# A change to a kernel

A Trainium2 kernel in raw Bass. Each change is traced through the code before it is run; then its result is given, and at the end why.

## The inputs

The reference program's inputs, by name, type and shape:

~~~text
L0_attn_x: float32 [2, 1024, 128]
L0_attn_Wq: float32 [512, 128]
L0_attn_Wk: float32 [512, 128]
L0_attn_Wv: float32 [1024, 128]
L0_attn_Wa: float32 [1024, 128]
L0_attn_ba: float32 [1024]
L0_attn_Wb: float32 [8, 128]
L0_attn_bb: float32 [8]
L0_attn_Wg: float32 [1024, 128]
L0_attn_Wo: float32 [128, 1024]
L0_attn_qc_w: float32 [512, 1, 4]
L0_attn_qc_b: float32 [512]
L0_attn_kc_w: float32 [512, 1, 4]
L0_attn_kc_b: float32 [512]
L0_attn_vc_w: float32 [1024, 1, 4]
L0_attn_vc_b: float32 [1024]
L0_attn_ln_w: float32 [128]
L0_attn_ln_b: float32 [128]
L0_ffn_router_w: float32 [8, 128]
L0_ffn_w1: float32 [128, 1536]
L0_ffn_w2: float32 [1536, 128]
L1_attn_w_kv_down: float32 [128, 128]
L1_attn_w_kv_up: float32 [128, 2048]
L1_attn_w_q: float32 [128, 1024]
L1_attn_w_out: float32 [1024, 128]
L1_ffn_W_router: float32 [128, 8]
L1_ffn_b_router: float32 [8]
L1_ffn_W1: float32 [8, 128, 512]
L1_ffn_b1: float32 [8, 512]
L1_ffn_W2: float32 [8, 512, 128]
L1_ffn_b2: float32 [8, 128]
~~~

## The kernel

This version passes the check below. Parts that the changes do not touch are left out, as marked.

~~~python
from contextlib import ExitStack
import concourse.bass as bass
from concourse import mybir
F32 = mybir.dt.float32
BF16 = mybir.dt.bfloat16
ALU = mybir.AluOpType
ACT = mybir.ActivationFunctionType
AX = mybir.AxisListType
P = 128
B, T, C = 2, 1024, 128
NT = B * T // P
H, DK, DV, TAPS = 8, 64, 128, 4
G = H * DK // P
TS = 64
NS = T // TS
CH = 16
NC = TS // CH
BK = 4
NB = CH // BK
# ... lines 20 to 25 left out
        self.order = list(dict.fromkeys(name.split(".")[0] for name in self.names))
# ... lines 27 to 31 left out
        return vector, sum((item in self.by_vector) == vector for item in filled)
class Chain:
    def __init__(self, engine, semaphore):
        self.engine, self.semaphore, self.count = engine, semaphore, 0
# ... lines 36 to 39 left out
def stage_end(nc, sems):
    numbers = sorted(s.num for s in sems)
    first = [n for n in numbers if n - 1 not in numbers]
    last = [n for n in numbers if n + 1 not in numbers]
    for lo, hi in zip(first, last):
        nc.gpsimd.sem_clear(range(lo, hi + 1))
    nc.all_engine_barrier()
# ... lines 47 to 90 left out
def delta_attention(nc, cst, ps, d, res):
    with ExitStack() as ctx:
        def sb(name, shape, dt=F32):
            return ctx.enter_context(nc.sbuf_tensor(name, shape, dt))
        def sem(name):
            return ctx.enter_context(nc.semaphore(name))
        HB = H * B
        NBLK = TS // BK
        N = B * TS
        HALF = 4 * N
# ... lines 101 to 137 left out
                def _(pool):
                    nc.gpsimd.memset(xT[:, :, 0:PAD], 0.0)
                    nc.gpsimd.memset(xT[:, :, PAD + T:], 0.0)
                    nc.gpsimd.memset(res[:, 0, :], 0.0)
                    make_constants(nc, pool, cst_made, cst)
# ... lines 143 to 168 left out
        last = sb("last", [P, 2, H, DK])
# ... lines 170 to 180 left out
        yT = sb("yT", [C, N])
# ... lines 182 to 189 left out
        every = list(S.values()) + [dve_chain, pool_chain]
# ... lines 191 to 381 left out
        def pool_prepare(pool, ring, f, nx, part, ends_before=0):
# ... lines 383 to 469 left out
        def act_k_rows(act, cc, b, pairs, base=B):
# ... lines 471 to 479 left out
        def act_decays(act, cc, b, base=B):
# ... lines 481 to 484 left out
            nc.scalar.copy(decay[:, B * (cc % 2) + b, :, :], ps[:, 4, :].rearrange("p (g v) -> p g v", g=G)).then_inc(
                S["f_kept"], 1)
        def dve_masks(dve, cc, b, base=B):
# ... lines 488 to 493 left out
            mm.then_inc(S["g_kept"], 1)
            nc.vector.tensor_tensor(qkm[:, B * (cc % 2) + b, :], ps[:, 5, QK_AT:QK_AT + P], cst["causal_head"][:, :],
                                    ALU.mult).then_inc(S["q_kept"], 1)
        GM_AT = [0, 96, 160]
# ... lines 498 to 500 left out
            def _(pe):
                for item in only_pre.names:
                    pe_item(pe, only_pre, 0, 0, item, 0, 0)
                pe.wait_ge(S["copied"], 16)
                for b in range(B):
                    pe_products(pe, 0, b, 0)
                    pe_decays(pe, 0, b, 0)
            @block.scalar
            def _(act):
                for item in only_pre.order:
                    act_item(act, only_pre, 0, 0, item)
                for b in range(B):
                    act_k_rows(act, 0, b, range(G), 0)
                    act_decays(act, 0, b, 0)
            @block.gpsimd
            def _(pool):
                nc.gpsimd.memset(o[:, 1, :, :, :], 0.0)
                pool_prepare(pool, only_pre, 0, 0, "near")
                pool.wait_ge(S["d_done"], 1)
                pool_ends(pool, 0, 0)
                pool.wait_ge(S["last_done"], B)
                pool_prepare(pool, only_pre, 0, 0, 0)
                pool_prepare(pool, only_pre, 0, 0, 1)
            @block.vector
            def _(dve):
                ch = Chain(dve, dve_chain)
                for slot in range(17):
                    dve_slot(dve, ch, only_pre, 0, 0, slot, 0)
                    if slot == 7:
                        scan(ch, nc.vector.tensor_tensor, 0, 0)
                for b in range(B):
                    dve_masks(dve, 0, b, 0)
        stage_end(nc, every)
        with nc.Fori(0, NS // 2) as it:
# ... lines 535 to 537 left out
            with nc.Block() as block:
                @block.tensor
                def _(pe):
# ... lines 541 to 546 left out
                    def start(cc, b):
# ... lines 548 to 556 left out
                        for g in range(G):
                            for half in halves_of_v:
                                mm = pe.matmul(zo[half, :, g, :], lhsT=state[:, b, g, half],
                                               rhs=kq[:, f, b, c, :, :, g, :, :].rearrange("p q i h s -> p (q i) (h s)"),
                                               start=False, stop=(g == G - 1), skip_group_check=True)
                        mm.then_inc(z_ready[b], 1)
                    def turn(cc, b, i):
                        pe.wait_ge(w_ready[b], NB * cc + i + 1)
                        if i < NB - 1:
                            pe.transpose(ps[0:BK * H, 2 + b, 0:P], w[:, b, i, :, :].rearrange("p h s -> p (h s)"),
                                         cst["ident"][:, :]).then_inc(wt_ready[b], 1)
                        else:
                            pe.transpose(ps[:, 2 + b, P:2 * P], w[:, b, :, :, :].rearrange("p i h s -> p (i h s)"),
                                         cst["ident"][:, :]).then_inc(wt_ready[b], 1)
                    def take_off(cc, b, i):
# ... lines 572 to 575 left out
                        lo = BK * H * (i + 1)
                        for half in halves_of_v:
                            mm = pe.matmul(ps[half, b, lo:P], lhsT=wtb[:, b, half], rhs=gm[:, n % 4, i, lo:P], start=False,
                                           stop=True, skip_group_check=True)
                        mm.then_inc(z_ready[b], 1)
                    def finish(cc, b):
# ... lines 582 to 589 left out
                        for g in range(G):
                            mm = pe.matmul(ps[:, 4, g * P:(g + 1) * P], lhsT=kfull[:, n % 4, g, :], rhs=wtf[:, b, :],
                                           start=True, stop=True, skip_group_check=True)
                        mm.then_inc(p_ready[b], 1)
# ... lines 594 to 596 left out
                        pe.matmul(ps[:, b, P:2 * P], lhsT=wtf[:, b, :], rhs=qkm[:, n % 4, :], start=False, stop=True,
                                  skip_group_check=True).then_inc(o_ready[b], 1)
# ... lines 599 to 650 left out
                def _(act):
                    def keep(cc, b, i):
                        act.wait_ge(wt_ready[b], NB * cc + i + 1)
                        if i < NB - 1:
                            nc.scalar.copy(wtb[:, b, :], ps[0:BK * H, 2 + b, 0:P]).then_inc(wt_kept[b], 1)
                        else:
                            if cc >= 1:
                                act.wait_ge(o_ready[b], cc)
                            nc.scalar.copy(wtf[:, b, :], ps[:, 2 + b, P:2 * P]).then_inc(wt_kept[b], 1)
# ... lines 660 to 740 left out
            def _(pe):
                for item in only_post.names:
                    pe_item(pe, only_post, 0, 1, item, 0, NS - 1)
            @block.scalar
            def _(act):
                for item in only_post.order:
                    act_item(act, only_post, 0, 1, item)
            @block.gpsimd
            def _(pool):
                ch = Chain(pool, pool_chain)
                pool_rstd(pool, ch, only_post, 0)
                pool_gate(pool, ch, only_post, 0)
            @block.vector
            def _(dve):
                ch = Chain(dve, dve_chain)
                for slot in range(16):
                    dve_slot(dve, ch, only_post, 0, 1, slot, NS - 1)
def layer_norm(nc, ctx, cst, ps, res, xT, name, loads=(), arrived=(), out=None):
    GT = 4
    groups = range(NT // GT)
    with ExitStack() as own:
        def sb(n, shape, dt=F32):
            return own.enter_context(nc.sbuf_tensor(f"{name}_{n}", shape, dt))
        total, mean, var, std = (sb(n, [P, NT]) for n in ("total", "mean", "var", "std"))
        sq = sb("sq", [P, NT, C])
        centred, squared, summed, rooted, done, turned, stored, chain = (
            ctx.enter_context(nc.semaphore(f"{name}_{n}")) for n in
# ... lines 768 to 771 left out
        with nc.Block() as block:
            @block.sync
            def _(sp):
                for semaphore, pairs in loads:
                    for dst, src in pairs:
                        sp.dma_start(dst, src).then_inc(semaphore, 16)
                for semaphore, transfers in arrived:
                    sp.wait_ge(semaphore, 16 * transfers)
                if out is not None:
                    for g in groups:
                        sp.wait_ge(done, g + 1)
                        sp.dma_start(of(out, g), of(res, g)).then_inc(stored, 16)
                    sp.wait_ge(stored, 16 * len(groups))
            @block.vector
            def _(dve):
# ... lines 787 to 792 left out
                for g in groups:
                    dve.wait_ge(squared, g + 1)
                    nc.vector.tensor_reduce(of(var, g), of(sq, g), axis=AX.X, op=ALU.add).then_inc(summed, 1)
# ... lines 796 to 801 left out
            def _(act):
# ... lines 803 to 805 left out
                for g in groups:
                    act.wait_ge(summed, g + 1)
                    nc.scalar.activation(of(std, g), of(var, g), ACT.Sqrt, bias=cst["eps"][:, 0:1], scale=1.0 / C).then_inc(
                        rooted, 1)
                if xT is not None:
                    for g in groups:
                        act.wait_ge(turned, g + 1)
                        nc.scalar.copy(xT[:, g * GT * P:(g + 1) * GT * P], ps[:, g, :])
            @block.tensor
            def _(pe):
                if xT is not None:
                    for g in groups:
                        pe.wait_ge(done, g + 1)
                        for t in range(GT):
                            mm = pe.transpose(ps[:, g, t * P:(t + 1) * P], res[:, GT * g + t, :], cst["ident"][:, :])
                        mm.then_inc(turned, 1)
NE = 8
TOP = 2
def route(nc, ctx, cst, ps, xT, wr, bias, comb, name):
    with ExitStack() as own:
        def sb(n, shape):
            return own.enter_context(nc.sbuf_tensor(f"{name}_{n}", shape, F32))
        score, shifted, part = sb("score", [P, NT, NE]), sb("shifted", [P, NT, NE]), sb("part", [P, NT, NE])
        above, equal = sb("above", [P, NT, NE, NE]), sb("equal", [P, NT, NE, NE])
        rank, total = sb("rank", [P, NT, NE]), sb("total", [P, NT])
        logits, scored, shift_done, exp_done, chain = (ctx.enter_context(nc.semaphore(f"{name}_{n}")) for n in
# ... lines 832 to 834 left out
        with nc.Block() as block:
            @block.tensor
            def _(pe):
                for n in range(NT):
                    mm = pe.matmul(out[:, n, :], lhsT=xT[:, n * P:(n + 1) * P], rhs=wr[:, :], start=True, stop=True,
                                   skip_group_check=True)
                mm.then_inc(logits, 1)
            @block.scalar
            def _(act):
                if bias is None:
                    act.wait_ge(logits, 1)
                    nc.scalar.activation(score[:, :, :], out, ACT.Sigmoid).then_inc(scored, 1)
                else:
                    act.wait_ge(shift_done, 1)
                    nc.scalar.activation(part[:, :, :], shifted[:, :, :], ACT.Exp).then_inc(exp_done, 1)
            @block.vector
            def _(dve):
# ... lines 852 to 863 left out
                mine = score[:, :, :].unsqueeze(3).to_broadcast(square)
# ... lines 865 to 871 left out
                if bias is not None:
                    dve.wait_ge(exp_done, 1)
# ... lines 874 to 880 left out
def experts(nc, ctx, cst, ps, xT, res, comb, w1, w2, widths, b1, b2, name):
    tiles = [w // P for w in widths]
    first = [sum(tiles[:e]) for e in range(NE + 1)]
    most = max(tiles)
    QT = 4
    PASSES = 2
    with ExitStack() as own:
        def sb(n, shape):
            return own.enter_context(nc.sbuf_tensor(f"{name}_{n}", shape, F32))
# ... lines 890 to 894 left out
        sems = {n: ctx.enter_context(nc.semaphore(f"{name}_{n}")) for n in
                "up rect_a rect_v relu_done kept_v down added start turned turned_kept bias_done chain".split()}
        total = first[NE]
        squared = b1 is None
        with nc.Fori(0, NT // QT // PASSES) as it:
            def part(s):
# ... lines 901 to 906 left out
            with nc.Block() as block:
                @block.tensor
                def _(pe):
# ... lines 910 to 918 left out
                    def down(E):
# ... lines 920 to 927 left out
                        for t in range(QT):
                            for j in range(tiles[e]):
                                mm = pe.matmul(ps[:, 4 + e % 2, t * P:(t + 1) * P], lhsT=hT[:, e % 2, j, t * P:(t + 1) * P],
                                               rhs=w2[:, first[e] + j, :], start=(j == 0), stop=(j == tiles[e] - 1),
                                               skip_group_check=True)
                        mm.then_inc(sems["down"], 1)
                    def bias(s):
                        pe.wait_ge(sems["start"], 1)
                        for t in range(QT):
                            mm = pe.transpose(ps[0:NE, 6, t * P:(t + 1) * P], now[:, s, t, :], cst["ident"][:, :])
                        mm.then_inc(sems["turned"], 1)
                        pe.wait_ge(sems["turned_kept"], s + 1)
                        for t in range(QT):
                            mm = pe.matmul(ps[:, 7, t * P:(t + 1) * P], lhsT=nowT[:, t, :], rhs=b2[:, :], start=True, stop=True,
                                           skip_group_check=True)
                        mm.then_inc(sems["bias_done"], 1)
# ... lines 944 to 955 left out
                def _(act):
                    for E in range(PASSES * NE):
                        e = E % NE
                        if e == 0 and not squared:
                            act.wait_ge(sems["turned"], E // NE + 1)
                            nc.scalar.copy(nowT[:, :, :], ps[0:NE, 6, :].rearrange("p (t e) -> p t e", t=QT)).then_inc(
                                sems["turned_kept"], 1)
                        for m, M in hidden(E):
# ... lines 964 to 968 left out
                            elif m % 2 == 0:
# ... lines 970 to 972 left out
                                nc.scalar.activation(place(e, m), ps[:, m % 4, :], ACT.Relu, bias=b1[:, m:m + 1]).then_inc(
                                    sems["rect_a"], 1)
                @block.vector
                def _(dve):
# ... lines 977 to 992 left out
                    def begin(s):
                        mine = res[:, bass.ts(part(s), QT), :]
                        if squared:
                            ch.step(nc.vector.tensor_copy(acc[:, :, :], mine))
                        else:
                            dve.wait_ge(sems["bias_done"], s + 1)
                            ch.step(nc.vector.tensor_tensor(acc[:, :, :], mine, ps[:, 7, :].rearrange("p (t c) -> p t c", t=QT),
                                                            ALU.add))
                    nc.vector.tensor_copy(now[:, :, :, :], comb[:, bass.ts(it, PASSES * QT), :].rearrange(
# ... lines 1002 to 1005 left out
                    for E in range(PASSES * NE):
# ... lines 1007 to 1011 left out
                            dve.wait_ge(sems["added"], QT * E)
                        for t in range(QT):
                            nc.vector.scalar_tensor_tensor(out=acc[:, t, :], in0=ps[:, 4 + e % 2, t * P:(t + 1) * P],
                                                           scalar=now[:, s, t, e:e + 1], in1=acc[:, t, :], op0=ALU.mult,
                                                           op1=ALU.add).then_inc(sems["added"], 1)
                        if e == NE - 1:
                            dve.wait_ge(sems["added"], QT * (E + 1))
                            ch.step(nc.vector.tensor_copy(res[:, bass.ts(part(s), QT), :], acc[:, :, :]))
                            if s + 1 < PASSES:
                                begin(s + 1)
            stage_end(nc, list(sems.values()))
# ... lines 1023 to 1277 stand in the diff
        @block.sync
        def _(sp):
            for semaphore, pairs in loads:
                for dst, src in pairs:
                    sp.dma_start(dst, src).then_inc(semaphore, 16)
        @block.tensor
# ... lines 1284 to 1291 stand in the diff
        def _(dve):
            for m in range(NT // 4):
                dve.wait_ge(out_done, m + 1)
                part = res[:, 4 * m:4 * m + 4, :]
                nc.vector.tensor_tensor(part, part, ps[:, m, :].rearrange("p (t c) -> p t c", t=4), ALU.add)
F0_WIDTHS = [128] * 4 + [256] * 4
F1_WIDTHS = [512] * NE
def program(nc, d, out):
    with ExitStack() as ctx:
        def sb(name, shape, dt=F32):
            return ctx.enter_context(nc.sbuf_tensor(name, shape, dt))
        ps = ctx.enter_context(nc.psum_tensor("ps", [P, 8, 512], F32))
        cst = {"ident": sb("ident", [P, P]), "centre": sb("centre", [P, P]), "mean_col": sb("mean_col", [P, 1]), "minus_half": sb("minus_half", [P, H]),
               "head_sum": sb("head_sum", [P, 2, P]), "same_head": sb("same_head", [P, P]), "eps": sb("eps", [P, 1]),
               "pair_rows": sb("pair_rows", [P, G]), "lower": sb("lower", [P, NE, NE]),
               "causal_head": sb("causal_head", [P, P]), "above_diag": sb("above_diag", [P, P], BF16),
               "ident16": sb("ident16", [P, P], BF16)}
        stream = sb("stream", [P, 1 + NT, C])
        res = stream[:, 1:, :]
        delta_attention(nc, cst, ps, d, stream)
        xT = sb("xTn", [C, B * T])
# ... lines 1313 to 1319 stand in the diff
            ff = sum(F0_WIDTHS)
            w1, w2, wr = (own.enter_context(nc.sbuf_tensor(n, shape, F32)) for n, shape in
# ... lines 1322 to 1328 stand in the diff
        layer_norm(nc, ctx, cst, ps, res, xT, "n1", arrived=[(attention_loaded, 4)])
        yT = sb("b_yT", [P, NP, B * T])
        softmax_attention(nc, ctx, cst, ps, (wdown, wq, wkv), xT, yT)
        ff = sum(F1_WIDTHS)
        w1, w2, wr = sb("f1_w1", [C, ff]), sb("f1_w2", [P, ff // P, C]), sb("f1_wr", [C, NE])
        b1, b2, br = sb("f1_b1", [P, ff // P]), sb("f1_b2", [NE, C]), sb("f1_br", [P, NE])
        f1_pairs = [(wr[:, :], d["f1_wr"]), (br[:, :], d["f1_br"].partition_broadcast(P)),
                    (w1[:, :].rearrange("c (e f) -> c e f", e=NE), d["f1_w1"]), (w2[:, :, :], d["f1_w2"]),
                    (b1[:, :], d["f1_b1"]), (b2[:, :], d["f1_b2"])]
        project_out(nc, ctx, ps, wout, yT, res, [(f1_loaded, f1_pairs)])
# ... lines 1339 to 1342 left out
def lay_out(i):
# ... lines 1344 to 1347 left out
    chan = lambda v, n: v.reshape(n, P).T
    taps = np.concatenate([a[pre + n + "_w"][:, 0, :] for n in ("qc", "kc", "vc")], 0).T
    rows = lambda w: w.reshape(-1, P, C).transpose(1, 0, 2)
    return {
        "xT": x.transpose(2, 0, 1), "x_tok": x.reshape(B, NT, TS, C).transpose(0, 2, 1, 3).reshape(P, NT, C),
        "WqT": a[pre + "Wq"].T, "WkT": a[pre + "Wk"].T, "WvT": a[pre + "Wv"].T, "WaT": a[pre + "Wa"].T,
        "WgT": a[pre + "Wg"].T, "WbT": a[pre + "Wb"].T,
# ... lines 1355 to 1374 left out
~~~

## The check

Each version is built for the chip and then run in the instruction-level simulator with its race detector on. The run must end, and the outputs must be finite and agree with the reference within bounds. A version can fail by a data race, a semaphore race, a deadlock, NaN or inf, wrong values, a read of memory that it has not written, or a refusal by the build. The simulator fills memory that was never written with NaN and refuses most reads of bytes that still belong to an earlier tile.

## Change 1, to the kernel above

~~~diff
--- before.py
+++ after.py
@@ -1023,255 +1023,244 @@
 AH, AD = 16, 64
 NP = AH // 2
 TT = T // P
+GP = 4
 def softmax_attention(nc, ctx, cst, ps, weights, xT, yT):
+    HD = AH * AD
+    wdown, wq, wkv = weights
     with ExitStack() as own:
         def sb(n, shape, dt=F32):
             return own.enter_context(nc.sbuf_tensor("b_" + n, shape, dt))
         def sem(n):
             return ctx.enter_context(nc.semaphore("b_" + n))
-        HD = AH * AD
-        wdown, wq, wkv = weights
         latT = sb("latT", [P, B * T])
-        pair_w = sb("pair_w", [P, 2, 3, P])
-        qT, kT = sb("qT", [P, 2, B * T]), sb("kT", [P, 2, B * T])
-        v = sb("v", [P, 2, NT, P])
-        prob = sb("prob", [P, 2, T])
-        probT = sb("probT", [P, 4, TT, P])
-        nmax, total, inv = sb("nmax", [P, 4]), sb("total", [P, 4, 2]), sb("inv", [P, 4, 2])
-        spread = sb("spread", [P, 2, 2, AD])
-        recipT = sb("recipT", [P, 2, P])
+        kT = sb("kT", [P, GP, B * T])
+        v = sb("v", [P, GP, B * TT, P])
+        prob = (sb("prob_long", [P, 2, T]), sb("prob_short", [P, 2, T // 2]))
+        probT = (sb("probT_long", [P, 2 * TT + 1, P]), sb("probT_short", [P, TT + 1, P]))
+        nmax, total, inv = sb("nmax", [P, 8]), sb("total", [P, 4, 2]), sb("inv", [P, 2, 2, AD])
         x_row = xT[:, :].rearrange("c (n b t) -> c b n t", b=B, t=TS)
-        y_row = yT[:, :, :].rearrange("c m (n b t) -> c m b n t", b=B, t=TS)
-        lat_kept, lat_done = sem("lat_kept"), sem("lat_done")
-        names = ("picked piece_done piece_kept_a piece_kept_v s_done max_done exp_done pt_done pt_kept_v pt_kept_a "
-                 "recip_done spread_done o_done recip_kept y_done")
-        sems = {n: sem(n) for n in names.split()}
-        PIECES = [(kind, m) for kind in ("q", "k", "v") for m in range(4)]
-        def project(pe, bank, f, piece):
-            kind, m = piece
-            if kind == "q":
-                return pe.matmul(bank, lhsT=pair_w[:, f, 0, :], rhs=x_row[:, m // 2, 8 * (m % 2):8 * (m % 2) + 8, :],
-                                 start=True, stop=True)
-            if kind == "k":
-                return pe.matmul(bank, lhsT=pair_w[:, f, 1, :], rhs=latT[:, m * 512:(m + 1) * 512], start=True, stop=True)
-            for t in range(4):
-                n = 4 * m + t
-                mm = pe.matmul(bank[:, t * P:(t + 1) * P], lhsT=latT[:, n * P:(n + 1) * P], rhs=pair_w[:, f, 2, :],
-                               start=True, stop=True, skip_group_check=True)
-            return mm
-        def keep_qk(bank, f, piece):
-            kind, m = piece
-            if kind == "q":
-                return nc.scalar.mul(qT[:, f, m * 512:(m + 1) * 512], bank, AD ** -0.5)
-            return nc.scalar.copy(kT[:, f, m * 512:(m + 1) * 512], bank)
-        def keep_v(bank, f, piece):
-            m = piece[1]
-            return nc.vector.tensor_copy(v[:, f, 4 * m:4 * m + 4, :], bank.rearrange("p (t c) -> p t c", t=4))
-        def pick(hp, f):
-            for j, (w, at) in enumerate(((wq, 0), (wkv, 0), (wkv, HD))):
-                nc.gpsimd.tensor_copy(pair_w[:, f, j, :], w[:, bass.ds(hp * P + at, P)] if not isinstance(hp, int) else
-                                      w[:, hp * P + at:hp * P + at + P]).then_inc(sems["picked"], 1)
-        with nc.Block() as block:
-            @block.gpsimd
-            def _(pool):
-                nc.gpsimd.memset(wq[:, HD:], 0.0)
-                nc.gpsimd.memset(wkv[:, 2 * HD:], 0.0)
-                pick(0, 0)
-            @block.tensor
-            def _(pe):
-                for m in range(4):
-                    pe.matmul(ps[:, m, :], lhsT=wdown[:, :], rhs=x_row[:, m // 2, 8 * (m % 2):8 * (m % 2) + 8, :], start=True,
-                              stop=True).then_inc(lat_done, 1)
-                pe.wait_ge(sems["picked"], 3)
-                for n, piece in enumerate(PIECES):
-                    if n == 4:
-                        pe.wait_ge(lat_kept, 4)
-                    if n >= 8:
-                        pe.wait_ge(sems["piece_kept_a"], n - 7)
-                    project(pe, ps[:, (n + 4) % 8, :], 0, piece).then_inc(sems["piece_done"], 1)
-            @block.scalar
-            def _(act):
-                for m in range(4):
-                    act.wait_ge(lat_done, m + 1)
-                    nc.scalar.copy(latT[:, m * 512:(m + 1) * 512], ps[:, m, :]).then_inc(lat_kept, 1)
-                for n, piece in enumerate(PIECES[:8]):
-                    act.wait_ge(sems["piece_done"], n + 1)
-                    keep_qk(ps[:, (n + 4) % 8, :], 0, piece).then_inc(sems["piece_kept_a"], 1)
-            @block.vector
-            def _(dve):
-                for n, piece in list(enumerate(PIECES))[8:]:
-                    dve.wait_ge(sems["piece_done"], n + 1)
-                    keep_v(ps[:, (n + 4) % 8, :], 0, piece)
-        stage_end(nc, list(sems.values()))
+        lat_done, lat_kept, piece_done, piece_kept_a, piece_kept_v = (sem(n) for n in (
+            "lat_done", "lat_kept", "piece_done", "piece_kept_a", "piece_kept_v"))
+        s_done, max_done, exp_done, recip_done, t_done, t_kept_a, t_kept_v, o_done, y_done = (sem(n) for n in (
+            "s_done", "max_done", "exp_done", "recip_done", "t_done", "t_kept_a", "t_kept_v", "o_done", "y_done"))
+        every = [lat_done, lat_kept, piece_done, piece_kept_a, piece_kept_v, s_done, max_done, exp_done, recip_done,
+                 t_done, t_kept_a, t_kept_v, o_done, y_done]
         order = [i for k in range(TT // 2) for i in (TT - 1 - k, k)]
-        pairs = [(f, b, i) for f in range(2) for b in range(B) for i in order]
-        W = len(pairs)
-        U = 2 * W
-        UF = U // 2
-        at_step = {f * UF + 2 + 2 * n: (f, n) for f in range(2) for n in range(len(PIECES))}
-        def tiles(u):
-            return pairs[u // 2][2] + 1
-        two_chunks = [sum(tiles(x) > 4 for x in range(u + 1)) for u in range(U)]
-        def turned(u):
-            return u + 1 + two_chunks[u]
-        with nc.Fori(0, NP // 2) as it:
+        units = [(m, b, i) for m in range(GP) for b in range(B) for i in order]
+        W = len(units)
+        def tiles(w):
+            return units[w][2] + 1
+        def short(w):
+            return w % 2
+        def chunks(w):
+            return (2 * tiles(w) + 1 + 3) // 4
+        first_chunk = [sum(chunks(x) for x in range(w)) for w in range(W + 1)]
+        by_scalar = [not short(w) and c % 2 == 0 for w in range(W) for c in range(chunks(w))]
+        def kept_by(g):
+            return by_scalar[g], sum(x == by_scalar[g] for x in by_scalar[:g + 1])
+        def through(w):
+            mine = by_scalar[:first_chunk[w + 1]]
+            return sum(mine), len(mine) - sum(mine)
+        def span_of(w, c):
+            return 4 * c, min(4 * c + 4, 2 * tiles(w) + 1)
+        PIECES = [("q", m, s) for m in range(GP) for s in range(4)] + [("k", m, s) for m in range(GP) for s in range(4)]
+        PIECES += [("v", n, 0) for n in range(B * TT)]
+        def kept_pieces(n):
+            return n % 2 == 0, n // 2 + 1
+        for grp in range(NP // GP):
             with nc.Block() as block:
-                @block.gpsimd
-                def _(pool):
-                    pick(2 * it + 1, 1)
-                    for w in range(W):
-                        if w == W // 2:
-                            pick(2 * it + 2, 0)
-                        pool.wait_ge(sems["recip_done"], w + 1)
-                        if w >= 2:
-                            pool.wait_ge(sems["o_done"], w - 1)
-                        nc.gpsimd.tensor_copy(spread[:, w % 2, :, :], inv[:, w % 4, :].unsqueeze(2).to_broadcast(
-                            [P, 2, AD])).then_inc(sems["spread_done"], 1)
+                def keep(by_act, n):
+                    kind, m, s = PIECES[n]
+                    bank = ps[:, n % 8, :]
+                    if kind == "q":
+                        dst = yT[:, GP * grp + m, s * 512:(s + 1) * 512]
+                        if by_act:
+                            return nc.scalar.mul(dst, bank, AD ** -0.5)
+                        return nc.vector.tensor_scalar(dst, bank, AD ** -0.5, None, ALU.mult)
+                    if kind == "k":
+                        dst, src = kT[:, m, s * 512:(s + 1) * 512], bank
+                    else:
+                        dst, src = v[:, :, m, :], bank.rearrange("p (g c) -> p g c", g=GP)
+                    return nc.scalar.copy(dst, src) if by_act else nc.vector.tensor_copy(dst, src)
                 @block.tensor
                 def _(pe):
-                    def scores(u):
-                        f, b, i = pairs[u // 2]
-                        h = u % 2
-                        if u == UF:
-                            pe.wait_ge(sems["piece_kept_a"], 8)
-                        if u >= 2:
-                            pe.wait_ge(sems["exp_done"], u - 1)
-                        rows = slice(AD * h, AD * h + AD)
-                        n = tiles(u) * P
-                        for c0 in range(0, n, 512):
-                            c1 = min(n, c0 + 512)
-                            last = c1 == n
-                            bank = ps[:, 2 * (u % 2) + c0 // 512, :]
-                            mm = pe.matmul(bank[:, 0:c1 - c0], lhsT=qT[rows, f, b * T + i * P:b * T + (i + 1) * P],
-                                           rhs=kT[rows, f, b * T + c0:b * T + c1], start=True, stop=not last,
-                                           skip_group_check=True)
-                            if last:
-                                mm = pe.matmul(bank[:, c1 - c0 - P:c1 - c0], lhsT=cst["ident16"][:, :],
-                                               rhs=cst["above_diag"][:, :], start=False, stop=True, skip_group_check=True)
-                        mm.then_inc(sems["s_done"], 1)
-                    def piece(u):
-                        f, n = at_step[u]
-                        if n == 0:
-                            pe.wait_ge(sems["picked"], 3 * (f + 1))
-                        a, vv = 8 * f + min(n, 8), 4 * f + max(n - 8, 0)
-                        if n > 8 or (n == 0 and f):
-                            pe.wait_ge(sems["piece_kept_v"], vv)
-                        elif a:
-                            pe.wait_ge(sems["piece_kept_a"], a)
-                        project(pe, ps[:, 7, :], 1 - f, PIECES[n]).then_inc(sems["piece_done"], 1)
-                    def turn(u):
-                        pe.wait_ge(sems["exp_done"], u + 1)
-                        if u >= 1:
-                            pe.wait_ge(sems["pt_kept_v"], u)
-                        for j in range(tiles(u)):
-                            if j == 4 and two_chunks[u] > 1:
-                                pe.wait_ge(sems["pt_kept_a"], two_chunks[u] - 1)
-                            mm = pe.transpose(ps[:, 4 + j // 4, (j % 4) * P:(j % 4 + 1) * P], prob[:, u % 2, j * P:(j + 1) * P],
-                                              cst["ident"][:, :])
-                            if j == min(4, tiles(u)) - 1 or j == tiles(u) - 1:
-                                mm.then_inc(sems["pt_done"], 1)
-                    def values(w):
-                        f, b, i = pairs[w]
-                        pe.wait_ge(sems["pt_kept_v"], 2 * w + 2)
-                        if tiles(2 * w) > 4:
-                            pe.wait_ge(sems["pt_kept_a"], two_chunks[2 * w + 1])
-                        if w == W // 2:
-                            pe.wait_ge(sems["piece_kept_v"], 4)
-                        if w >= 1:
-                            pe.wait_ge(sems["y_done"], w)
-                        for j in range(i + 1):
-                            for h in range(2):
-                                cols = slice(AD * h, AD * h + AD)
-                                pe.matmul(ps[cols, 6, 0:P], lhsT=v[:, f, b * TT + j, cols], rhs=probT[:, (2 * w + h) % 4, j, :],
-                                          start=(j == 0), stop=(j == i), skip_group_check=True)
-                        pe.wait_ge(sems["spread_done"], w + 1)
-                        pe.transpose(ps[:, 6, P:2 * P], spread[:, w % 2, :, :].rearrange("p h c -> p (h c)"),
-                                     cst["ident"][:, :]).then_inc(sems["o_done"], 1)
-                    scores(0)
-                    for u in range(U + 1):
-                        if u + 1 < U:
-                            scores(u + 1)
-                        if u in at_step:
-                            piece(u)
-                        if u < U:
-                            turn(u)
-                        if u >= 2 and u % 2 == 0:
-                            values(u // 2 - 1)
+                    if grp == 0:
+                        for m in range(4):
+                            pe.matmul(ps[:, 4 + m, :], lhsT=wdown[:, :], rhs=x_row[:, m // 2, 8 * (m % 2):8 * (m % 2) + 8, :],
+                                      start=True, stop=True).then_inc(lat_done, 1)
+                    for n, (kind, m, s) in enumerate(PIECES):
+                        bank = ps[:, n % 8, :]
+                        if n >= 8:
+                            by_act, count = kept_pieces(n - 8)
+                            pe.wait_ge(piece_kept_a if by_act else piece_kept_v, count)
+                        if grp == 0 and n == 4:
+                            pe.wait_ge(lat_kept, 4)
+                        if kind == "q":
+                            hp = GP * grp + m
+                            mm = pe.matmul(bank, lhsT=wq[:, hp * P:(hp + 1) * P], rhs=x_row[:, s // 2, 8 * (s % 2):8 * (s % 2) + 8, :],
+                                           start=True, stop=True)
+                        elif kind == "k":
+                            hp = GP * grp + m
+                            mm = pe.matmul(bank, lhsT=wkv[:, hp * P:(hp + 1) * P], rhs=latT[:, s * 512:(s + 1) * 512],
+                                           start=True, stop=True)
+                        else:
+                            mm = pe.matmul(bank, lhsT=latT[:, m * P:(m + 1) * P],
+                                           rhs=wkv[:, HD + GP * P * grp:HD + GP * P * (grp + 1)], start=True, stop=True)
+                        mm.then_inc(piece_done, 1)
                 @block.scalar
                 def _(act):
-                    def exponent(u):
-                        w, h = u // 2, u % 2
-                        n = tiles(u) * P
-                        act.wait_ge(sems["max_done"], u + 1)
-                        if u >= 2:
-                            act.wait_ge(sems["pt_done"], turned(u - 2))
-                        if w >= 4:
-                            act.wait_ge(sems["recip_done"], w - 3)
-                        src = ps[:, 2 * (u % 2):2 * (u % 2) + 2, :].rearrange("p k e -> p (k e)")[:, 0:n]
-                        nc.scalar.activation(prob[:, u % 2, 0:n], src, ACT.Exp, bias=nmax[:, u % 4:u % 4 + 1],
-                                             accum_out=total[:, w % 4, h:h + 1]).then_inc(sems["exp_done"], 1)
-                    for u in range(U + 2):
-                        if u < U:
-                            exponent(u)
-                        if u - 1 in at_step and at_step[u - 1][1] < 8:
-                            f, n = at_step[u - 1]
-                            act.wait_ge(sems["piece_done"], len(PIECES) * f + n + 1)
-                            keep_qk(ps[:, 7, :], 1 - f, PIECES[n]).then_inc(sems["piece_kept_a"], 1)
-                        if 1 <= u <= U and tiles(u - 1) > 4:
-                            x = u - 1
-                            act.wait_ge(sems["pt_done"], turned(x))
-                            if x >= 4:
-                                act.wait_ge(sems["o_done"], x // 2 - 1)
-                            rest = tiles(x) - 4
-                            nc.scalar.copy(probT[:, x % 4, 4:tiles(x), :], ps[:, 5, 0:rest * P].rearrange(
-                                "p (j t) -> p j t", j=rest)).then_inc(sems["pt_kept_a"], 1)
-                        if u >= 3 and u % 2 == 1:
-                            w = (u - 3) // 2
-                            act.wait_ge(sems["o_done"], w + 1)
-                            if w >= 2:
-                                act.wait_ge(sems["y_done"], w - 1)
-                            nc.scalar.copy(recipT[:, w % 2, :], ps[:, 6, P:2 * P]).then_inc(sems["recip_kept"], 1)
+                    if grp == 0:
+                        for m in range(4):
+                            act.wait_ge(lat_done, m + 1)
+                            nc.scalar.copy(latT[:, m * 512:(m + 1) * 512], ps[:, 4 + m, :]).then_inc(lat_kept, 1)
+                    for n in range(0, len(PIECES), 2):
+                        act.wait_ge(piece_done, n + 1)
+                        keep(True, n).then_inc(piece_kept_a, 1)
                 @block.vector
                 def _(dve):
-                    def row_max(u):
-                        n = tiles(u) * P
-                        dve.wait_ge(sems["s_done"], u + 1)
-                        if u >= 4:
-                            dve.wait_ge(sems["exp_done"], u - 3)
-                        src = ps[:, 2 * (u % 2):2 * (u % 2) + 2, :].rearrange("p k e -> p (k e)")[:, 0:n]
-                        nc.vector.tensor_reduce(nmax[:, u % 4:u % 4 + 1], src, axis=AX.X, op=ALU.max, negate=True).then_inc(
-                            sems["max_done"], 1)
-                    row_max(0)
-                    for u in range(U + 2):
-                        if u + 1 < U:
-                            row_max(u + 1)
-                        if u < U:
-                            dve.wait_ge(sems["pt_done"], u + 1 + (two_chunks[u - 1] if u else 0))
-                            if u >= 4:
-                                dve.wait_ge(sems["o_done"], u // 2 - 1)
-                            k = min(4, tiles(u))
-                            nc.vector.tensor_copy(probT[:, u % 4, 0:k, :], ps[:, 4, 0:k * P].rearrange(
-                                "p (j t) -> p j t", j=k)).then_inc(sems["pt_kept_v"], 1)
-                            if u % 2:
-                                w = u // 2
-                                dve.wait_ge(sems["exp_done"], u + 1)
-                                if w >= 4:
-                                    dve.wait_ge(sems["spread_done"], w - 3)
-                                nc.vector.reciprocal(inv[:, w % 4, :], total[:, w % 4, :]).then_inc(sems["recip_done"], 1)
-                        if u in at_step and at_step[u][1] >= 8:
-                            f, n = at_step[u]
-                            dve.wait_ge(sems["piece_done"], len(PIECES) * f + n + 1)
-                            keep_v(ps[:, 7, :], 1 - f, PIECES[n]).then_inc(sems["piece_kept_v"], 1)
-                        if u >= 3 and u % 2 == 1:
-                            w = (u - 3) // 2
-                            f, b, i = pairs[w]
-                            dve.wait_ge(sems["recip_kept"], w + 1)
-                            view = "p (m n t) -> p m n t"
-                            nc.vector.tensor_tensor(y_row[:, bass.ds(2 * it + f, 1), b, 2 * i:2 * i + 2, :],
-                                                    ps[:, 6, 0:P].rearrange(view, m=1, n=2),
-                                                    recipT[:, w % 2, :].rearrange(view, m=1, n=2),
-                                                    ALU.mult).then_inc(sems["y_done"], 1)
-            stage_end(nc, list(sems.values()))
+                    for n in range(1, len(PIECES), 2):
+                        dve.wait_ge(piece_done, n + 1)
+                        keep(False, n).then_inc(piece_kept_v, 1)
+            def scores_of(w, h):
+                if short(w):
+                    return ps[:, 4 + h, 0:tiles(w) * P]
+                return ps[:, 2 * h:2 * h + 2, :].rearrange("p k e -> p (k e)")[:, 0:tiles(w) * P]
+            with nc.Block() as block:
+                @block.tensor
+                def _(pe):
+                    def score_parts(w):
+                        return (tiles(w) + 1) // 2
+                    def scores(w, part):
+                        m, b, i = units[w]
+                        if part == 0 and w >= 2:
+                            pe.wait_ge(exp_done, 2 * (w - 2) + 2)
+                        c0, c1 = 256 * part, min(256 * part + 256, tiles(w) * P)
+                        last = c1 == tiles(w) * P
+                        for h in range(2):
+                            rows = slice(AD * h, AD * h + AD)
+                            mm = pe.matmul(scores_of(w, h)[:, c0:c1], lhsT=yT[rows, GP * grp + m, b * T + i * P:b * T + (i + 1) * P],
+                                           rhs=kT[rows, m, b * T + c0:b * T + c1], start=True, stop=not last,
+                                           skip_group_check=True)
+                        if last:
+                            for h in range(2):
+                                mm = pe.matmul(scores_of(w, h)[:, c1 - P:c1], lhsT=cst["ident16"][:, :],
+                                               rhs=cst["above_diag"][:, :], start=False, stop=True, skip_group_check=True)
+                            mm.then_inc(s_done, 1)
+                    def turn(w, c):
+                        n, g = tiles(w), first_chunk[w] + c
+                        lo, hi = span_of(w, c)
+                        pe.wait_ge(exp_done, 2 * w + (1 if hi <= n else 2))
+                        if g >= 1:
+                            by_act, count = kept_by(g - 1)
+                            pe.wait_ge(t_kept_a if by_act else t_kept_v, count)
+                        for t in range(lo, hi):
+                            out = ps[:, 6, (t - lo) * P:(t - lo + 1) * P]
+                            if t < 2 * n:
+                                mm = pe.transpose(out, prob[short(w)][:, t // n, (t % n) * P:(t % n + 1) * P], cst["ident"][:, :])
+                            else:
+                                pe.wait_ge(recip_done, w + 1)
+                                mm = pe.transpose(out, inv[:, w % 2, :, :].rearrange("p h c -> p (h c)"), cst["ident"][:, :])
+                        mm.then_inc(t_done, 1)
+                    def values(w, j):
+                        m, b, i = units[w]
+                        n = tiles(w)
+                        if j == 0:
+                            a, d = through(w)
+                            pe.wait_ge(t_kept_v, d)
+                            if a:
+                                pe.wait_ge(t_kept_a, a)
+                            if w >= 1:
+                                pe.wait_ge(y_done, w)
+                        for h in range(2):
+                            cols = slice(AD * h, AD * h + AD)
+                            mm = pe.matmul(ps[cols, 7, 0:P], lhsT=v[:, m, b * TT + j, cols], rhs=probT[short(w)][:, h * n + j, :],
+                                           start=(j == 0), stop=(j == n - 1), skip_group_check=True)
+                        if j == n - 1:
+                            mm.then_inc(o_done, 1)
+                    for w in range(2):
+                        for part in range(score_parts(w)):
+                            scores(w, part)
+                    for w in range(W + 1):
+                        ahead = score_parts(w + 2) if w + 2 < W else 0
+                        behind = tiles(w - 1) if w >= 1 else 0
+                        turns = chunks(w) if w < W else 1
+                        for c in range(turns):
+                            if w < W:
+                                turn(w, c)
+                            for k in range((ahead + behind) * c // turns, (ahead + behind) * (c + 1) // turns):
+                                if k < ahead:
+                                    scores(w + 2, k)
+                                else:
+                                    values(w - 1, k - ahead)
+                @block.scalar
+                def _(act):
+                    def exponent(w, h):
+                        act.wait_ge(max_done, 2 * w + h + 1)
+                        if w >= 2:
+                            act.wait_ge(t_done, first_chunk[w - 1])
+                        nc.scalar.activation(prob[short(w)][:, h, 0:tiles(w) * P], scores_of(w, h), ACT.Exp,
+                                             bias=nmax[:, (2 * w + h) % 8:(2 * w + h) % 8 + 1],
+                                             accum_out=total[:, w % 4, h:h + 1]).then_inc(exp_done, 1)
+                    def keep_turned(w, c):
+                        act.wait_ge(t_done, first_chunk[w] + c + 1)
+                        if w >= 2:
+                            act.wait_ge(y_done, w - 1)
+                        lo, hi = span_of(w, c)
+                        nc.scalar.copy(probT[short(w)][:, lo:hi, :], ps[:, 6, 0:(hi - lo) * P].rearrange(
+                            "p (j t) -> p j t", j=hi - lo)).then_inc(t_kept_a, 1)
+                    for h in range(2):
+                        exponent(0, h)
+                    for w in range(W):
+                        mine = [c for c in range(chunks(w)) if by_scalar[first_chunk[w] + c]]
+                        for c in mine[:1]:
+                            keep_turned(w, c)
+                        if w + 1 < W:
+                            exponent(w + 1, 0)
+                        for c in mine[1:2]:
+                            keep_turned(w, c)
+                        if w + 1 < W:
+                            exponent(w + 1, 1)
+                        for c in mine[2:]:
+                            keep_turned(w, c)
+                @block.vector
+                def _(dve):
+                    def row_max(w, h):
+                        dve.wait_ge(s_done, w + 1)
+                        k = (2 * w + h) % 8
+                        nc.vector.tensor_reduce(nmax[:, k:k + 1], scores_of(w, h), axis=AX.X, op=ALU.max, negate=True).then_inc(
+                            max_done, 1)
+                    def keep_turned(w, c):
+                        dve.wait_ge(t_done, first_chunk[w] + c + 1)
+                        lo, hi = span_of(w, c)
+                        nc.vector.tensor_copy(probT[short(w)][:, lo:hi, :], ps[:, 6, 0:(hi - lo) * P].rearrange(
+                            "p (j t) -> p j t", j=hi - lo)).then_inc(t_kept_v, 1)
+                    def divide(w):
+                        m, b, i = units[w]
+                        dve.wait_ge(o_done, w + 1)
+                        nc.vector.tensor_tensor(yT[:, GP * grp + m, b * T + i * P:b * T + (i + 1) * P], ps[:, 7, 0:P],
+                                                probT[short(w)][:, 2 * tiles(w), :], ALU.mult).then_inc(y_done, 1)
+                    for w in range(2):
+                        for h in range(2):
+                            row_max(w, h)
+                    for w in range(W + 1):
+                        if w < W:
+                            dve.wait_ge(exp_done, 2 * w + 2)
+                            nc.vector.reciprocal(inv[:, w % 2, :, :], total[:, w % 4, :].unsqueeze(2).to_broadcast([P, 2, AD])).then_inc(
+                                recip_done, 1)
+                        mine = [c for c in range(chunks(w)) if not by_scalar[first_chunk[w] + c]] if w < W else []
+                        for c in mine[:1]:
+                            keep_turned(w, c)
+                        if w + 2 < W:
+                            row_max(w + 2, 0)
+                        for c in mine[1:2]:
+                            keep_turned(w, c)
+                        if w + 2 < W:
+                            row_max(w + 2, 1)
+                        for c in mine[2:]:
+                            keep_turned(w, c)
+                        if w >= 1:
+                            divide(w - 1)
+            stage_end(nc, every)
 def project_out(nc, ctx, ps, wout, yT, res, loads):
     out_done = ctx.enter_context(nc.semaphore("b_out_done"))
     with nc.Block() as block:
@@ -1284,8 +1273,10 @@
         def _(pe):
             for n in range(NT):
                 for m in range(NP):
-                    mm = pe.matmul(ps[:, n // 4, (n % 4) * P:(n % 4 + 1) * P], lhsT=yT[:, m, n * P:(n + 1) * P],
-                                   rhs=wout[:, m, :], start=(m == 0), stop=(m == NP - 1), skip_group_check=True)
+                    for b in range(B):
+                        mm = pe.matmul(ps[b * TS:(b + 1) * TS, n // 4, (n % 4) * P:(n % 4 + 1) * P],
+                                       lhsT=yT[:, m, b * T + n * TS:b * T + (n + 1) * TS], rhs=wout[:, m, :], start=(m == 0),
+                                       stop=(m == NP - 1), skip_group_check=True)
                 if n % 4 == 3:
                     mm.then_inc(out_done, 1)
         @block.vector
@@ -1313,7 +1304,7 @@
         comb = sb("comb", [P, NT, NE])
         HD = AH * AD
         wdown, wout = sb("wdown", [C, P]), sb("wout", [P, NP, C])
-        wq, wkv = sb("wq", [C, HD + P]), sb("wkv", [P, 2 * HD + P])
+        wq, wkv = sb("wq", [C, HD]), sb("wkv", [P, 2 * HD])
         f0_loaded, attention_loaded, f1_loaded = (ctx.enter_context(nc.semaphore(n)) for n in
                                                   ("f0_loaded", "attention_loaded", "f1_loaded"))
         with ExitStack() as own:
@@ -1322,7 +1313,7 @@
                           (("f0_w1", [C, ff]), ("f0_w2", [P, ff // P, C]), ("f0_wr", [C, NE])))
             layer_norm(nc, ctx, cst, ps, res, xT, "n0", arrived=[(f0_loaded, 3)], loads=[
                 (f0_loaded, [(wr[:, :], d["f0_wr"]), (w1[:, :], d["f0_w1"]), (w2[:, :, :], d["f0_w2"])]),
-                (attention_loaded, [(wdown[:, :], d["w_kv_down"]), (wq[:, 0:HD], d["w_q"]), (wkv[:, 0:2 * HD], d["w_kv_up"]),
+                (attention_loaded, [(wdown[:, :], d["w_kv_down"]), (wq[:, :], d["w_q"]), (wkv[:, :], d["w_kv_up"]),
                                     (wout[:, :, :], d["w_out"])])])
             route(nc, ctx, cst, ps, xT, wr, None, comb, "r0")
             experts(nc, ctx, cst, ps, xT, res, comb, w1, w2, F0_WIDTHS, None, None, "f0")
~~~

### Trace

1. Hunks in order.
- `GP = 4` is new. `softmax_attention` gets new buffers: kT, v, and long/short pairs of prob and probT, plus nmax, total and inv. pair_w, qT, spread and recipT go.
- The `Fori` becomes `for grp in range(NP // GP)` with two blocks. The first is a projection over banks 0..7 with `piece_*`. The second is attention: scores in banks 0..5, turned chunks in 6, values in 7.
- `project_out` does one matmul per batch b into 64 partitions.
- wq and wkv lose their padding columns, and their DMAs take the whole tensors.

2. Space per partition: latT 8192, kT 4·2048·4 = 32768, v 4·16·128·4 = 32768, prob 8192 + 4096, probT 17·512 + 9·512 = 13312, and nmax, total and inv 32 + 32 + 1024. That makes 100416 bytes. Live around it: yT 65536, stream 8704, xTn 8192, comb 512, wdown 512, wout 4096, wq 4096, wkv 8192, constants about 3900. The printed sum is near 204200. The Trainium skill's SBUF page leaves about 208 KiB (212992), so more than 8 KiB stay free. Unseen allocations cannot be summed, but the printed ones fit.

3. Projection. PIECES holds 16 q, 16 k and 16 v, 48 in all. lat uses banks 4..7, and pieces 0..3 use banks 0..3.
- At n = 4, `pe.wait_ge(lat_kept, 4)` frees banks 4..7 and orders latT.
- At n = 8, kept_pieces(0) = (True, 1), so PE waits piece_kept_a 1, which is piece 0 by scalar. At n = 9 it waits piece_kept_v 1, which is piece 1.
- At n = 47 it waits for piece 39 on the vector side, count 20, and 39 is the twentieth odd piece.
- Does v fit? The output is 512 columns, and dst `v[:, :, m, :]` is [P, 4, P] against a source split into g = 4. Shapes agree.
- wq slices reach 8·128 = 1024 = HD, and wkv reaches 2048. The padding is not needed.

4. Layout. q goes to yT column s·512, batch-major by x_row, and latT has the same order. Scores read `b * T + i * P`, and v's tile index is b·TT + j. All agree. `divide` overwrites only the q block of its own unit, whose scores are already consumed.

5. Units of one (m, b) run i = 7,0,6,1,5,2,4,3, so even w is long (tiles 8,7,6,5) and odd w short (1,2,3,4).
- Long scores use banks 2h and 2h+1, short ones bank 4+h. The short maximum is 512 columns.
- Each 256-column part has start=True, which clears bank bits. The mask matmul adds only to the last 128 columns, just written by the last part, so its bits are set.
- The two row tiles (h = 0 and 1) write different banks. No conflict.

6. Chunk counts: w=0 has n=8, so (16+1+3)//4 = 5 chunks, with spans 0-4, 4-8, 8-12, 12-16 and 16-17. probT_long has 17 slots, which fits. by_scalar for w=0 is T,F,T,F,T. w=1 has one chunk, F. w=2 (n=7) has 4 chunks, T,F,T,F.

7. Can the three queues finish the first unit? Bank 6 is single-buffered, so each turn waits for the preceding keep, and the interleaving decides. PE first issues scores(0) and scores(1), giving s_done = 2. For w = 0, `ahead = score_parts(2)`. units[2] has i = 6 and 7 tiles, so there are (7+1)//2 = 4 parts. behind = 0 and turns = 5. The ranges 4·c//5 .. 4·(c+1)//5 give:
- c=0: none
- c=1: part 0
- c=2: part 1
- c=3: part 2
- c=4: part 3

In each trip `turn(w, c)` comes before the parts.

8. Scalar queue: exp(0,0), exp(0,1), keep(0,0), exp(1,0), keep(0,2), exp(1,1), keep(0,4). Vector queue: row_max of units 0 and 1, reciprocal(0), keep(0,1), row_max(2,0), keep(0,3), row_max(2,1).

9. Run:
- turn(0,0) passes on exp_done 1 and raises t_done to 1. Scalar keeps it, t_kept_a = 1.
- turn(0,1) passes, t_done = 2. Vector, past exp_done 2 and the reciprocal, keeps chunk 1, t_kept_v = 1. PE issues scores(2,0) on exp_done 2.
- turn(0,2) passes on t_kept_v 1, t_done = 3. PE issues scores(2,1). Scalar does exp(1,0) on max_done 3, then keeps chunk 2, t_kept_a = 2.
- turn(0,3) has spans 12-16 and waits exp_done 2 and t_kept_a 2. It passes, t_done = 4. PE issues scores(2,2).
- turn(0,4) has g = 4. kept_by(3) looks at by_scalar[3] = False and counts two F in T,F,T,F. PE waits t_kept_v ≥ 2.

10. Who gives the second t_kept_v? It is keep(0,3) on vector, since `for c in mine[1:2]` stands behind `row_max(w + 2, 0)`. That row_max begins with `dve.wait_ge(s_done, w + 1)` for unit 2, value 3. s_done is raised only under `if last:`. For unit 2, last holds for part 3 alone (c0 = 768, c1 = 896 = 7·128). Part 2 ends at 768, which is not last. Part 3 is issued in trip c=4, after turn(0,4).

11. Is there another source? No printed line raises s_done except that part, and nothing on scalar raises t_kept_v. Scalar goes on through exp(1,1), then keep(0,4) waits t_done 5 and stops too. PE waits for vector, vector waits for PE, and scalar waits for PE. The Trainium skill's PSUM page gives VectorE a strict FIFO queue, so keep(0,3) cannot overtake. On PE, part 3 stands behind the wait on its own sequencer. No timing changes the cycle.

12. Remaining places.
- probT reuse: scalar waits y_done w-1, and vector passes divide(w-2) first.
- prob reuse is covered by t_done first_chunk[w-1], which also covers inv.
- Bank 7 is covered by y_done w.
- In `divide`, probT's last slot is covered through o_done and through(w).
- In `project_out`, b = 0 and 1 fall into different quadrants, so the interleaved starts clear separate bits. Tile n % 4 = 1 starts after the preceding group has ended.
- Operands: no GpSimd on PSUM. The reciprocal reads a broadcast SBUF source, and tensor_scalar reads PSUM into fp32 SBUF. Nothing found that is illegal.

13. Weighing: no certain refusal and no unordered access comes before this point. In the first attention block of group 0, PE at turn(0,4), vector at row_max(2,0) and scalar at keep(0,4) stop on every schedule. The forecast is a deadlock.

Verdict before the run: it deadlocks (chance of passing: 3 in 100).

### Result

The version deadlocked.

~~~text
DeadlockException: Deadlock detected!
simulate(): machine quiescent with 18 timeline(s) still parked — deadlock:
  core 0 I-4265: parked on SemWait { wait: SyncWait { sync_type: semaphore, id: 194, ant_name: Some("b_t_kept_v"), wait_mode: sem_ge_imm, wait_value: Some(2), wait_reg: None }, receive_overhead_ns: 12 }
  core 0 I-6598: parked on SemWait { wait: SyncWait { sync_type: semaphore, id: 192, ant_name: Some("b_t_done"), wait_mode: sem_ge_imm, wait_value: Some(5), wait_reg: None }, receive_overhead_ns: 8 }
  core 0 I-7193: parked on SemWait { wait: SyncWait { sync_type: semaphore, id: 188, ant_name: Some("b_s_done"), wait_mode: sem_ge_imm, wait_value: Some(3), wait_reg: None }, receive_overhead_ns: 7 }
[cut]
~~~

## Trying a fix

Step 10 found it, with steps 9 and 11. `b_t_kept_v` 2 is PE's wait in `turn(0, 4)`, `b_s_done` 3 is vector's in `row_max(2, 0)`, `b_t_done` 5 is scalar's in `keep_turned(0, 4)`; the rest is cut. Vector must finish unit w's keeps before either `row_max(w + 2, h)`.

~~~diff
--- before.py
+++ after.py
@@ -1249,14 +1249,9 @@
                                 recip_done, 1)
                         mine = [c for c in range(chunks(w)) if not by_scalar[first_chunk[w] + c]] if w < W else []
-                        for c in mine[:1]:
+                        for c in mine:
                             keep_turned(w, c)
                         if w + 2 < W:
-                            row_max(w + 2, 0)
-                        for c in mine[1:2]:
-                            keep_turned(w, c)
-                        if w + 2 < W:
-                            row_max(w + 2, 1)
-                        for c in mine[2:]:
-                            keep_turned(w, c)
+                            for h in range(2):
+                                row_max(w + 2, h)
                         if w >= 1:
                             divide(w - 1)
~~~

Vector's keeps of unit w now need only turns of w, so PE passes its last turn and issues the last part of `scores(w + 2, part)`. Both maxima follow, then `divide(w - 1)`. Scalar's `exponent(w + 1, h)` needs maxima of the preceding trip, so no new cycle arises, the three-chunk short unit included. Counts and buffer sizes stay. Reuse of `nmax`, `total`, `inv`, `prob` and `probT` remains ordered; a hidden value fault or race is the remaining risk. Chance of passing: 88 in 100.

The patched version failed with a data race.

~~~text
RaceCondition: Single-core race (core 0)
WRITE(b_probT_short) without proper synchronization with prior op READ(b_probT_short) which is DVE instruction #2668, but this WRITE is only synchronized with DVE instructions through #2665.
Prior Instruction I-7219 : DVE TensorTensor wait:S[b_o_done]>=2 out=[dt.float32@b_yT_set:[[16384, 128], [1, 128]]] in=[dt.float32@ps_set+3584:[[4096, 128], [1, 128]], dt.float32@b_probT_short_set+256:[[1152, 128], [1, 128]]] op=AluOpType.mult  update:S[b_y_done]++1
Current Instruction I-7223 : DVE TensorCopy wait:S[b_t_done]>=11 out=[dt.float32@b_probT_short_set:[[1152, 128], [1, 512]]] in=[dt.float32@ps_set+3072:[[4096, 128], [1, 512]]]  update:S[b_t_kept_v]++1
~~~

### A second try, on top of the first

The deadlock is gone; a data race it hid shows. The prior read is `divide(1)`, which waits `b_o_done` 2 and reads `probT_short` at element 256, slot 2. The write is vector's `keep_turned(3, 0)`: `first_chunk[3]` is 5 + 1 + 4 = 10, so it waits `b_t_done` 11 and fills slots 0 to 3. In trip 2 vector runs `keep_turned(2, 3)`, two `row_max`, then `divide(1)`: #2665 to #2668. PE's wait before `turn(3, 0)` covers only #2665, and queue order does not count as synchronization. The added vector `keep_turned` lacks scalar's `act.wait_ge(y_done, w - 1)`. The repair must wait for `divide(w - 2)` before reusing its buffer. Inside this function the wait serves long and short units alike.

~~~diff
--- before.py
+++ after.py
@@ -1232,4 +1232,6 @@
                     def keep_turned(w, c):
                         dve.wait_ge(t_done, first_chunk[w] + c + 1)
+                        if w >= 2:
+                            dve.wait_ge(y_done, w - 1)
                         lo, hi = span_of(w, c)
                         nc.vector.tensor_copy(probT[short(w)][:, lo:hi, :], ps[:, 6, 0:(hi - lo) * P].rearrange(
~~~

For unit 3 the wait asks for `y_done` 2, raised by `divide(1)` itself, so the write follows the read. In general `divide(w - 2)` stands in trip w - 1, before every keep of unit w, so the wait cannot create a cycle. Reuse of `nmax` and `inv` is already ordered through `exp_done`. No memory or semaphore is added. Another same-engine hazard or a value fault beyond this point remains possible, but none shows in the printed lines. Chance of passing: 88 in 100.

The patched version passed the check.

The pass bears out both edits together; the second was never run alone, and nothing ran on a chip. They cure both faults but give up the maxima between vector's keeps. "must finish unit w's keeps before either" is too strong: by the printed queue order, `row_max(w + 2, 0)` behind `mine[1:2]` suffices (not run). The first try's "remains ordered" was false for `probT` under this checker. For long units the `y_done` wait adds unneeded order: vector's keeps miss the slot that `divide(w - 2)` reads.

## Why change 1 failed

The deadlock rule: an engine's queue cannot pass a wait, so work that raises a count must not stand behind a wait that needs this count. It comes from the code's waits plus the PSUM page's strict FIFO for VectorE and ScalarE. Before the change, PE issued `scores(u + 1)` whole before `turn(u)`, so `row_max(u + 1)` could stand before vector's keep.

The first try's run showed a second fault. For these two VectorE instructions, the checker asks that a write over bytes that an earlier one reads have a semaphore path from that read; it does not take queue order for one. No run shows that a chip would go wrong there. Before the change vector only wrote `probT`, and multiplied by `recipT`. The new `divide` reads the last slot of `probT`, which makes vector a reader of a buffer that it also refills.

A chip would hang in the first fault as well, since no timing changes the counts (not run there).

The trace in hindsight. The forecast was right, by the real cause. Steps 7 to 11 decided it, and they hold.

Step 12 closed the `probT` reuse with "vector passes divide(w-2) first", which is issue order on one queue. The first try's run refused exactly that once the deadlock was gone. The patched version has vector's keeps wait for `y_done` from unit 2 on, and it passed. The race lies in unit 3, behind the point where the queues stopped, so the verdict did not depend on it.

The space sum in step 2 left out unseen allocations; the build got through, which settles it.

To carry over. When work for a later unit is spread between the steps of a current one, and a consumer queue needs that work's final increment before it frees a single buffer, list each queue's order for the first unit and check that the final part is issued before the producer waits for that buffer. When a buffer gains a reader on the compute engine that refills it, look for a semaphore wait, an explicit drain or a barrier between that read and the next write, since this checker did not accept VectorE's queue order.
